# A change to a kernel

A Trainium2 kernel in raw Bass. Each change is traced through the code before it is run; then its result is given, and at the end why.

## The inputs

From the reference program:

~~~python
kernel_name = 'mk_gps_d1_gnn_r8_c30f04'
~~~

The reference program's inputs, by name, type and shape:

~~~text
x: float32 [1250, 512]
src: int32 [20000]
dst: int32 [20000]
L0_gnn_eps: float32 []
L0_gnn_W1: float32 [512, 1024]
L0_gnn_b1: float32 [1024]
L0_gnn_g1: float32 [1024]
L0_gnn_be1: float32 [1024]
L0_gnn_W2: float32 [1024, 512]
L0_gnn_b2: float32 [512]
L0_gnn_g2: float32 [512]
L0_gnn_be2: float32 [512]
L0_mix_Wq: float32 [512, 512]
L0_mix_bq: float32 [512]
L0_mix_Wk: float32 [512, 512]
L0_mix_bk: float32 [512]
L0_mix_Wv: float32 [512, 512]
L0_mix_bv: float32 [512]
L0_mix_Wp: float32 [512, 512]
L0_mix_bp: float32 [512]
L0_ffn_hash_proj: float32 [4, 512, 64]
L0_ffn_W1: float32 [64, 512, 256]
L0_ffn_W2: float32 [64, 256, 512]
~~~

## The kernel

This version passes the check below. Parts that the changes do not touch are left out, as marked.

~~~python
import concourse.bass as bass
from concourse import mybir
from contextlib import ExitStack
import math
F32 = mybir.dt.float32
I32 = mybir.dt.int32
U32 = mybir.dt.uint32
BF16 = mybir.dt.bfloat16
F16 = mybir.dt.float16
F32R = mybir.dt.float32r
ALU = mybir.AluOpType
ACT = mybir.ActivationFunctionType
AX = mybir.AxisListType
N = 1250
NT = 10
D = 512
HID = 1024
NE = 20000
ET = 157
WIN = 28
WMAX, KSLOT = 44, 960
OHG = 4
SPREAD = 15
BATCH = [(0, 1), (1, 3), (3, 6), (6, 10)]
NX, NY = 6, 4
CH = [(0, 418), (418, 416), (834, 416)]
NEXP = 64
CAP = 156
FILL = 10
def rows(i):
    return min(128, N - 128 * i)
def window(t, m):
    a, b = 128 * t, min(128 * (t + m), NE)
    sigma = math.sqrt(128 * m) * N * max(a + b, 256) / (NE * NE)
    return 2 * math.ceil((N * (b * b - a * a) / (NE * NE) + 2 + 6 * sigma) / 2)
def edge_groups():
    best, pick = [0.0] * (ET + 1), [None] * ET
    for t in reversed(range(ET)):
        for m in range(1, min(4, ET - t) + 1):
            w = window(t, m)
            work = m * (33 + w) + 2 * (16 + w) + (best[t + m])
            if w <= WMAX and 5 * m * w <= KSLOT // 2 and (pick[t] is None or work < best[t]):
                best[t], pick[t] = work, (t, m, w)
    out, t = [], 0
    while t < ET:
        out.append(pick[t])
        t += pick[t][1]
    return out
GRP = edge_groups()
NG = len(GRP)
def front_schedule():
    due = []
    def at(t, *step):
        due.append((t, len(due), step))
# ... lines 55 to 132 left out
LATE = 3
GROUPS = [(0, 4), (4, 8), (8, NT)]
ARGMAX = [(0, 3), (3, 6), (6, 8), (8, NT)]
def route_order():
    order = [("lgp", i) for i in range(5)]
    for i in range(NT):
        order += [("lgp", i)] if i >= 5 else []
        order += [("lgt", i), ("lgc", i)]
        order += [("am", q) for q, (_, e) in enumerate(ARGMAX) if e == i + 1]
    for i in range(NT):
        order += [("rt", i), ("xac", i)]
    return order + [("pick",)]
def bank_plan(order):
    filled, plan = [0] * 8, {}
    def fill(key, *banks):
        for b in banks:
            filled[b] += 1
        plan[key] = [(b, filled[b]) for b in banks]
# ... lines 151 to 203 left out
def expert_order():
    order = [("tr", 0)]
    for r in range(32):
        order += [("tr", r + 1)] if r + 1 < 32 else []
        order.append(("up", r))
        order += [("down", r - 1)] if r >= 2 else []
        order.append(("hid", r))
        order += [("down", 0)] if r == 0 else []
    return order + [("down", 31)]
def eviction_order():
    order = expert_order()
    for r in range(32 - LATE, 31):
        order.remove(("down", r))
        order.insert(order.index(("hid", r + 1)) + 1, ("down", r))
    return order
def gnn_mix_moe(nc, x_in, edg_in, chk_in, wcol_in, low_in, w1g, w2g, wqkvp, hp_in, vec_in, brow_in, cst_in, we_in, out):
    xn_d = nc.dram_tensor("xn_rows", [N, D], F32, kind="Internal").ap()
    xx_d = nc.dram_tensor("xx_rows", [N, D], F32, kind="Internal").ap()
    y_d = nc.dram_tensor("y_rows", [2 * N, D], F32, kind="Internal").ap()
    with ExitStack() as ctx:
        def sb(name, shape, dt=F32):
            return ctx.enter_context(nc.sbuf_tensor(name, shape, dt))
        def sem(name):
            return ctx.enter_context(nc.semaphore("s_" + name))
        mm, transpose = nc.tensor.matmul, nc.tensor.transpose
        V, A, G = nc.vector, nc.scalar, nc.gpsimd
        SPLIT, END = 20240, 44204
        cuts = [0, 5000, 10000, SPLIT, 27896, 32896, 36992, END]
        with ExitStack() as names:
            ROUND = [names.enter_context(nc.sbuf_tensor(f"ROUND_{q}", [128, cuts[q + 1] - cuts[q]], F32R))
                     for q in range(len(cuts) - 1)]
        BIG1 = sb("BIG1", [128, SPLIT])
        BIG2 = sb("BIG2", [128, END - SPLIT])
        def big(first, size):
            return BIG1[:, first:first + size] if first < SPLIT else BIG2[:, first - SPLIT:first - SPLIT + size]
        def rounded(first, size):
            q = max(k for k in range(len(ROUND)) if cuts[k] <= first)
            return ROUND[q][:, first - cuts[q]:first - cuts[q] + size]
        def by(ap, k):
            return ap.rearrange("p (k n) -> p k n", k=k)
        XA = sb("XA", [128, NT, D])
        CST = sb("CST", [128, 743])
        VEC = sb("VEC", [128, 45])
        XG4 = sb("XG4", [128, D])
        KSUM = sb("KSUM", [128, D])
        KVB = sb("KVB", [128, 4, 128])
        KSB = sb("KSB", [128, 4, 128])
        KS32 = sb("KS32", [128, 4, 32])
        EDG = sb("EDG", [128, 2, ET], I32)
        LOROW = sb("LOROW", [1, NG], I32)
        FLAG = sb("FLAG", [1, 4])
        FLAGI = sb("FLAGI", [1, 4], I32)
        EST = sb("EST", [128, 4])
        DC = sb("DC", [128, 2])
        IC = sb("IC", [128, 2], I32)
        ST = sb("ST", [128, NT, 6])
        MV = sb("MV", [128, NT, 2])
        RR = sb("RR", [128, NT])
        NM = sb("NM", [128, NT])
        RP1 = sb("RP1", [128, NT])
        BST = sb("BST", [128, 2, 3, 6])
        BMV = sb("BMV", [128, 2, 8])
        NBQ = sb("NBQ", [128, 4])
        BQ1 = sb("BQ1", [128, 4])
        OPE = sb("OPE", [128, 1])
        EPS = sb("EPS", [128, 1])
        TRIB = sb("TRIB", [128, 128], BF16)
        ONEB = sb("ONEB", [128, 128], BF16)
        TIDX = sb("TIDX", [128, 32], I32)
        SCIDX = sb("SCIDX", [128, 32], I32)
        PS = ctx.enter_context(nc.psum_tensor("PS", [128, 8, 512], F32))
        IDN = CST[:, 0:128]
        TRI = CST[:, 128:256]
        IOTA = CST[:, 256:544]
        BD = CST[:, 544:672]
        VAL = CST[:, 672:682]
        AID = CST[:, 682:702]
        ONE = CST[:, 742:743]
        b1, g1, be1 = VEC[:, 0:8], VEC[:, 8:16], VEC[:, 16:24]
        b2, g2, be2, bq = VEC[:, 24:28], VEC[:, 28:32], VEC[:, 32:36], VEC[:, 36:40]
        bv = VEC[:, 41:45]
        XT0, XN0, AT0, QT0, KK0, TM0, RW0, BR0, OH0 = 0, 10000, 20240, 27896, 32896, 34944, 36992, 41088, 42112
        XT, HTL, HTH = by(big(XT0, 5000), 4), by(rounded(XT0, 5000), 4), by(rounded(XT0 + 5000, 5000), 4)
        HTHf = HTH.bitcast(F32)
        XN, XNL, XNH = by(big(XN0, 5120), NT), by(rounded(XN0, 5120), NT), by(rounded(XN0 + 5120, 5120), NT)
        XNHf, XNLf = XNH.bitcast(F32), XNL.bitcast(F32)
        AT16 = by(big(AT0, 6250).bitcast(F16), NT)
        ATR = [rounded(AT0 + 6400 + 418 * s, 418) for s in range(3)]
        QT = by(big(QT0, 5000), 4)
        QZL, QZH = by(rounded(QT0, 5000), 4), by(rounded(RW0, 5000), 4)
        QZHf = QZH.bitcast(F32)
        GTS = by(big(KK0, 2048), 4)
        TMP = by(big(TM0, 2048), 4)
        WV = by(big(TM0, 2048), 4)
        WK, WQ = by(big(RW0, 2048), 4), by(big(RW0 + 2048, 2048), 4)
        PHI = [TMP[:, 0, :], TMP[:, 2, :], big(KK0, 512), big(KK0 + 512, 512)]
        BK, BP = big(BR0, 512), KSB[:, :, :].rearrange("p r e -> p (r e)")
        KEYOH = by(big(XT0 + 5000, OHG * KSLOT // 2).bitcast(F16), OHG)
        SRCOH = big(XT0 + 7240, OHG * 256).bitcast(F16).rearrange("p (g m w) -> p g m w", g=OHG, m=4)
        KEYF, SMF, NSM = (big(XT0 + 8264 + ET * q, ET) for q in range(3))
        IOTA16 = big(XT0 + 5000 + OHG * KSLOT // 2, NT * WMAX // 2).bitcast(F16)
        DIF = by(big(XT0 + 8884, 512).bitcast(F16), 8)
        WP = by(big(OH0, 2048), 4)
        CHK, WCOL = by(big(KK0, 2 * ET).bitcast(I32), 2), big(KK0 + 3 * ET, ET)
        SELB = big(XT0 + 9868, 128)
        KBI, REL, ORD = (big(XT0 + 9396 + ET * q, ET) for q in range(3))
        FRWi = big(KK0 + 2 * ET, ET)[0:1, :].bitcast(I32)
        ZR = [XG4[:, 0:418], KVB[:, :, :].rearrange("p r e -> p (r e)")[:, 0:418], XG4[:, 0:418]]
        ML, MH = by(rounded(AT0, 2048), 4), by(rounded(AT0 + 2048, 2048), 4)
        MHf = MH.bitcast(F32)
        W1, W1L, W1H = by(big(XN0, 4096), 8), by(rounded(XN0, 4096), 8), by(rounded(XN0 + 4096, 4096), 8)
        W1Hf = W1H.bitcast(F32)
        W2AT = [KK0 + 2048 * t for t in range(4)]
        W2, W2L, W2H = ([by(f(a + d, 1024), 8) for a in W2AT] for f, d in ((big, 1024), (rounded, 1024), (rounded, 0)))
        H1AT = [QT0 + N * t for t in range(4)] + [AT0 + N * t for t in range(4)]
        H1, H1L = [big(a, N) for a in H1AT], [rounded(a, N) for a in H1AT]
        H1HAT = [AT0 + 4 * N, AT0 + 5 * N, BR0, BR0 + N, SPLIT - N, 10124, 10124 + N, 10124 + 2 * N]
        H1H = [rounded(a, N) for a in H1HAT]
        H1Hf = [a.bitcast(F32) for a in H1H]
        H2 = by(big(XT0, 5000), 4)
        HPX = by(big(XT0 + 5000, 1028), 4)
        HP = HPX[:, :, 0:256]
        ZERO = KVB[:, :, :].rearrange("p r e -> p (r e)")
        XNF = XN
        GXW = big(TM0, 512)
        OHW = big(TM0 + 512, 256)
        IOTAW = IOTA[:, 0:250]
        TM2 = by(big(41088, 2048), 4)
        RB = big(43136, 1024)
        RT = big(XT0, 4608)
        LG = big(41232, 2560).rearrange("p (a e) -> p a e", a=4 * NT)
        WIN1, WIN2 = (big(43792 + 160 * q, 160).rearrange("p (i a b) -> p i a b", i=NT, a=4) for q in range(2))
        IOTB, REV = big(44112, 32).bitcast(BF16), big(44144, 32).bitcast(BF16)
        AHL = big(44176, 20).bitcast(BF16)
        AHI, ALO = AHL[:, 0:20], AHL[:, 20:40]
        S1 = big(18316, 1924)
        off = [0]
        def scr(n):
            off[0] += n
            return S1[:, off[0] - n:off[0]]
        IOTAQ = scr(64).bitcast(F16)
        BEFORE = scr(16).rearrange("p (a b) -> p a b", a=4)
        SAME = scr(20)
        MX, IR, RANK = scr(40), scr(40), scr(40)
        PICK = scr(80).rearrange("p (i k h) -> p i k h", i=NT, k=2)
        REST = scr(20)
        SEL = scr(10).bitcast(BF16)
        SELI, ODDI = scr(20).bitcast(I32), scr(20).bitcast(I32)
        ODD, SIGN, BASE, PAIR = scr(20), scr(20), scr(20), scr(20)
        RAW, POSf, QS = scr(20), scr(20), scr(20)
        NM2, RSTD, VHX = scr(NT), scr(32), scr(32)
        BSX = scr(12).rearrange("p (j a) -> p j a", j=2)
        MVX = scr(4).rearrange("p (j a) -> p j a", j=2)
        SHX, NWT = scr(2).bitcast(I32), scr(2)
        FIRST = scr(1)
        QP = scr(10).bitcast(F16)
        OHS = scr(320).bitcast(BF16).rearrange("p (i e) -> p i e", i=NT)
        EQB = scr(768).bitcast(BF16).rearrange("p (a e) -> p a e", e=NEXP)
        OHE = RT[:, 0:640].bitcast(BF16).rearrange("p (i k e) -> p i k e", i=NT, k=2)
        PRD = RT[:, 640:1920].rearrange("p (i k e) -> p i k e", i=NT, k=2)
        LQ = RT[:, 1920:3200].bitcast(BF16).rearrange("p (a q) -> p a q", a=20)
        RP, RPH, RPL = (RT[:, 3200 + 320 * q:3520 + 320 * q].bitcast(BF16).rearrange("p (a r) -> p a r", a=20)
                        for q in range(3))
        VIDX = RT[:, 4200:4264].rearrange("p (a r) -> p a r", a=2)
        XG = [TM2[:, 0, :], TM2[:, 1, :], TM2[:, 2, :], XG4[:, :], big(4608, D), big(5120, D)]
        HG = S1[:, 900:1412].rearrange("p (s d) -> p s d", s=2)
        HT = TM2[:, 3, :].rearrange("p (s d) -> p s d", s=2)
        XTT = [a[:, :, :].rearrange("p r e -> p (r e)") for a in (KSB, KVB)]
        YS = [RB[:, 0:512], RB[:, 512:1024], KSUM[:, :], big(4096, D)]
        YL = big(20240, 10240).rearrange("p (i a d) -> p i a d", i=NT, a=2)
        HOT = by(rounded(KK0, 1250 * LATE), LATE)
        YHI, YLO = (by(rounded(36992 + 512 * LATE * q, 512 * LATE), LATE) for q in range(2))
        LTK, LTQ = big(36992 + 1024 * LATE, LATE), by(big(36992 + 1025 * LATE, 5 * LATE), LATE)
        yv = y_d.rearrange("(t a) d -> t a d", a=2)
        ring = [big(q, 2048) for q in [6028, 8076, 14220, 16268, *W2AT, 10124, 12172, *range(20240, 30481, 2048)]]
        ring += [XA[:, 4 * q:4 * q + 4, :].rearrange("p i d -> p (i d)") for q in range(2)]
        ring += [big(0, 2048), big(2048, 2048)]
        NR = len(ring)
        NPR = NR // 2
        HALVED = [NPR, 31]
        def slot(e):
            return e if e < NR else slot(2 * ((e - NR) // 2) + (e - NR) % 2)
        order = front_schedule()
        plan = bank_plan(order)
        ro = expert_order()
        def at_of(key):
            return plan[key][0]
        full = [sem(f"full{b}") for b in range(8)]
        moved = [sem(f"moved{b}") for b in range(8)]
        sd_row = [sem(f"d_row{i}") for i in range(NT)]
        sd_edg, sd_cst, sd_vec, sd_brow, sd_w1, sd_hp, sd_yz, sd_out = (
            sem("d_" + n) for n in ("edg", "cst", "vec", "brow", "w1", "hp", "yz", "out"))
        sd_w2 = [sem(f"d_w2{q}") for q in range(2)]
        sd_w = {n: sem("d_w" + n) for n in "kvqp"}
        sd_we = [sem(f"d_we{q}") for q in range(NPR)]
        sd_half, sd_xal = sem("d_half"), sem("d_xal")
        sd_xx = [sem(f"d_xx{g}") for g in range(len(GROUPS))]
        sd_xg = [sem(f"d_xg{q}") for q in range(NX)]
        sd_ys = [sem(f"d_ys{q}") for q in range(NY)]
        (s_pool, s_key, s_dif, s_oh, s_soa, s_sod, s_koh, s_st, s_sq, s_rr, s_xn, s_xh, s_xl, s_res0, s_kr, s_ke,
         s_phi, s_ksum, s_g, s_ope, s_qr, s_qe, s_q, s_atr, s_agg, s_hth, s_htl, s_qz, s_qzl,
         s_kvt, s_mh) = (
            sem(n) for n in ("pool", "key", "dif", "oh", "soa", "sod", "koh", "st", "sq", "rr", "xn", "xh", "xl", "res0",
                             "kr", "ke", "phi", "ksum", "g", "ope", "qr", "qe", "q", "atr",
                             "agg", "hth", "htl", "qz", "qzl", "kvt", "mh"))
        s_hot, s_xz = sem("hot"), sem("xz")
        (s_link, s_w1h, s_w1s, s_w2s, s_nv, s_ns, s_nb, s_relu, s_h1h, s_h1s, s_xst, s_rstd, s_nm, s_sel, s_par, s_lgz, s_ohs, s_lq,
         s_tidx, s_res, s_most) = (
            sem(n) for n in ("link", "w1h", "w1s", "w2s", "nv", "ns", "nb", "relu", "h1h", "h1s", "xst", "rstd", "nm", "sel",
                             "par", "lgz", "ohs", "lq", "tidx", "res", "most"))
        fu = {n: sem("fu_" + n) for n in
              ("load", "idx", "w", "row", "xt", "xc", "up", "gelu", "down", "yc", "sc", "xg", "ys", "hid", "dve", "tab", "end", "nrm", "fin", "drop", "dy")}
        ra = {n: sem("ra_" + n) for n in ("one", "sum", "end", "x", "t", "u", "s")}
        ra.update({n: fu[n] for n in ("idx", "row", "dve")})
        M2 = CAP - 64
        EX = big(20240, 2048)
        L2 = big(22288, 20 * M2).rearrange("p (a q) -> p a q", a=20)
        R2F = big(24336, 20 * NEXP).rearrange("p (a e) -> p a e", a=20)
        V2 = big(26384, NEXP)[0:M2, :]
        V3 = big(26448, NEXP)[0:M2, :]
        T2 = big(26512, NEXP)[0:M2, :].bitcast(I32)
        S2 = big(26576, NEXP)[0:M2, :].bitcast(I32)
        XRAW = big(26660, D)[0:M2, :]
        DROP, DIDX = big(27172, 20), big(27192, 20).bitcast(I32)
        IT, IS = big(26640, 1)[0:M2, :].bitcast(I32), big(26641, 1)[0:M2, :].bitcast(I32)
        DSTC, SRCC = EDG[:, 1, :], EDG[:, 0, :]
        NKEY = {"key": 1, "bad": 2, "flag": 3}
        TILES = [0] + [t + m for t, m, _ in GRP]
        SRC_ON_ACT = [g % 3 != 0 for g in range(NG)]
        def stored(sems, last, n):
            return [(sems[q % n], 16 * (q // n + 1)) for q in range(max(0, last - n + 1), last + 1)]
        LAST = [(31 - LATE - q) // NY + 1 for q in range(NY)]
        def conv_free(j):
            if j % NT == NT - 1:
                b, use = plan["agg", j // NT][3]
                return full[b], use
            return s_agg, (j // NT) * (NT - 1) + j % NT + 1
        def end_of_experts(eng):
            b, use = at_of(("down", 31))
            eng.wait_ge(full[b], use)
            for sm, value in stored(sd_ys, 31 - LATE, NY):
                eng.wait_ge(sm, value)
        def tensor(pe):
            def products(o, ah, al, bh, bl, first, last):
                mm(o, ah, bh, start=first, stop=False)
                mm(o, ah, bl, start=False, stop=False)
                return mm(o, al, bh, start=False, stop=last)
            def bank(key):
                b, use = at_of(key)
                if use > 1:
                    pe.wait_ge(moved[b], use - 1)
                return b, use
            for step in order:
# ... lines 457 to 523 left out
                elif kind == "z":
# ... lines 525 to 530 left out
                    for r in range(4):
                        ins = mm(PS[32 * r:32 * r + 32, b, 0:w], KS32[:, r, :], QT[:, r, o:o + w], start=True, stop=True)
                    ins.then_inc(full[b], 1)
                elif kind == "flag":
# ... lines 535 to 537 left out
                elif kind == "agg":
# ... lines 539 to 544 left out
                    for f4 in range(4):
                        b, use = plan["agg", c][f4]
                        f = slice(128 * f4, 128 * f4 + 128)
                        if i == 0:
                            pe.wait_ge(moved[b], use - 1)
                        mm(PS[:, b, 0:w], XNH[0:n, i, f], ATR[j % 3][0:n, 0:w], start=(i == 0), stop=False)
                        ins = mm(PS[:, b, 0:w], XNL[0:n, i, f], ATR[j % 3][0:n, 0:w], start=False, stop=(i == NT - 1))
                        if i == NT - 1:
                            ins.then_inc(full[b], 1)
# ... lines 554 to 612 left out
            def rows_of_x(f):
                pe.wait_ge(s_res0, NT)
                for g, (a, e) in enumerate(GROUPS):
                    b, use = bank(("xat", f, g))
                    for i in range(a, e):
                        ins = transpose(PS[:, b, 128 * (i - a):128 * (i - a) + rows(i)], XA[0:rows(i), i, 128 * f:128 * f + 128],
                                        IDN[0:rows(i), 0:rows(i)])
                    ins.then_inc(full[b], 1)
# ... lines 621 to 670 left out
            b, use = bank("below0")
            mm(PS[:, b, 0:512], TRIB[:, :], OHS[:, 0:8, :], start=True, stop=False)
            for q in range(1, 8):
                ins = mm(PS[:, b, 64 * q:512], ONEB[:, :], OHS[:, 0:8 - q, :], start=False, stop=(q == 7))
            ins.then_inc(full[b], 1)
            b, use = bank("below1")
            mm(PS[:, b, 0:128], TRIB[:, :], OHS[:, 8:10, :], start=True, stop=False)
            for q in range(1, 9):
                mm(PS[:, b, 0:128], ONEB[:, :], OHS[:, 8 - q:10 - q, :], start=False, stop=False)
            mm(PS[:, b, 64:128], ONEB[:, :], OHS[:, 0, :], start=False, stop=True).then_inc(full[b], 1)
            b, use = bank("slots")
            pe.wait_ge(s_par, 6)
            for j in range(20):
                if j % 10 == 0:
                    pe.wait_ge(s_lq, j // 10 + 1)
                mm(PS[:, b, 0:32], LQ[:, j, :], RPH[:, j, :], start=(j == 0), stop=False)
                ins = mm(PS[:, b, 0:32], LQ[:, j, :], RPL[:, j, :], start=False, stop=(j == 19))
            ins.then_inc(full[b], 1)
            b, use = at_of("most")
# ... lines 690 to 696 left out
            for step in ro:
# ... lines 698 to 704 left out
                elif kind == "up":
# ... lines 706 to 711 left out
                    for k in range(4):
                        for j in range(2):
                            buf = ring[slot(2 * r + j)]
                            ins = mm(PS[64 * j:64 * j + 64, b, 0:256], XTT[s][:, 128 * k + 64 * j:128 * k + 64 * j + 64],
                                     buf[:, 256 * k:256 * k + 256], start=(k == 0), stop=(k == 3))
# ... lines 717 to 721 left out
                else:
# ... lines 723 to 726 left out
                    for f2 in range(2):
                        for j in range(2):
                            buf = ring[slot(2 * r + j)]
                            ins = mm(PS[64 * j:64 * j + 64, b, :], HT[:, s, 128 * f2 + 64 * j:128 * f2 + 64 * j + 64],
                                     buf[:, 1024 + 512 * f2:1024 + 512 * f2 + 512], start=(f2 == 0), stop=(f2 == 1))
# ... lines 732 to 737 left out
            for i in range(NT + 1):
                for j, ts in ((i, range(LATE - 1)), (i - 1, range(LATE - 1, LATE))):
                    if 0 <= j < NT:
                        n, (b, use) = rows(j), at_of(("fin", j))
                        for t in ts:
# ... lines 743 to 746 left out
                            if j == 0:
                                pe.wait_ge(s_hot, t + 1)
                                bd, ud = at_of(("down", 32 - LATE + t))
                                pe.wait_ge(moved[bd], ud)
                            mm(PS[0:n, b, :], HOT[:, t, 128 * j:128 * j + n], YHI[:, t, :], start=(t == 0), stop=False)
                            ins = mm(PS[0:n, b, :], HOT[:, t, 128 * j:128 * j + n], YLO[:, t, :], start=False,
                                     stop=(t == LATE - 1))
                        if j < i:
                            ins.then_inc(full[b], 1)
        def vector(dve):
            done = [0]
            def link(ins):
                done[0] += 1
                ins.then_inc(s_link, 1)
                dve.wait_ge(s_link, done[0])
            KBIi, SMIi = KBI.bitcast(I32), ORD.bitcast(I32)
            dve.wait_ge(sd_cst, 16)
            V.tensor_copy(IOTA16[:, 0:288], IOTA)
            V.tensor_scalar(IOTA16[:, 288:NT * WMAX], IOTA[:, 0:NT * WMAX - 288], 288.0, None, ALU.add).then_inc(s_oh, 1)
            dve.wait_ge(s_pool, 1)
            for step in order:
# ... lines 768 to 778 left out
                elif kind == "prep":
# ... lines 780 to 783 left out
                    link(V.scalar_tensor_tensor(REL, REL, float(WIN), WCOL, ALU.add, ALU.subtract))
                    V.tensor_reduce(EST[:, 0:1], REL[:, 0:ET - 1], AX.X, ALU.max)
                    link(V.tensor_copy(EST[0:32, 2:3], REL[0:32, ET - 1:ET]))
                    V.tensor_tensor(KBI[0:1, 0:ET - SPREAD], FRWi[:, SPREAD:ET], FRWi[:, 0:ET - SPREAD], ALU.subtract)
                    link(V.tensor_tensor(EST[:, 0:1], EST[:, 0:1], EST[:, 2:3], ALU.max))
                    V.scalar_tensor_tensor(EST[:, 0:1], EST[:, 1:2], -1000.0, EST[:, 0:1], ALU.mult,
                                           ALU.max).then_inc(s_key, 1)
                    link(V.tensor_reduce(FLAG[0:1, 2:3], KBI[0:1, 0:ET - SPREAD], AX.X, ALU.min))
                    V.tensor_scalar(FLAG[0:1, 3:4], FLAG[0:1, 2:3], -1000.0, 1000.0, ALU.mult, ALU.add)
                    dve.wait_ge(sd_vec, 16)
# ... lines 794 to 823 left out
                elif kind == "ksc":
                    (b, use), (b2, use2) = plan[("ks",)]
                    dve.wait_ge(full[b2], use2)
                    V.tensor_copy(KSUM[:, :], PS[:, b, :]).then_inc(moved[b], 1)
                    V.tensor_tensor(KS32[:, :, :], BD[:, 48:80].unsqueeze(1).broadcast_to([128, 4, 32]),
                                    PS[:, b2, 0:4].unsqueeze(2).broadcast_to([128, 4, 32]), ALU.mult).then_inc(moved[b2], 1)
                elif kind == "oh":
# ... lines 831 to 945 left out
            def residual(i):
                n, (b, use) = rows(i), at_of(("p", i))
                dve.wait_ge(moved[b], use)
                V.scalar_tensor_tensor(XA[0:n, i, :], XA[0:n, i, :], NM[0:n, i:i + 1], BP[0:n, :], ALU.add,
                                       ALU.add).then_inc(s_res0, 1)
            def norm(t, s, m, key, buf, gam, bet):
                for c, (o, w) in enumerate(CH):
                    b, use = at_of((*key, c))
                    dve.wait_ge(moved[b], use)
                    ins = V.bn_stats(BST[:, s, c, :], buf[:, o:o + w])
                    if c == 2:
                        link(ins)
                link(V.bn_aggr(m[:, 0:2], BST[:, s, :, :].rearrange("p c k -> p (c k)")))
                V.tensor_scalar(m[:, 2:3], m[:, 1:2], 1e-5, None, ALU.add).then_inc(s_nv, 1)
                dve.wait_ge(s_ns, t + 1)
# ... lines 961 to 981 left out
            def add_x(f):
                for g, (a, e) in enumerate(GROUPS):
                    o, w = 128 * a, min(128 * e, N) - 128 * a
                    b, use = at_of(("xat", f, g))
                    dve.wait_ge(full[b], use)
                    dve.wait_ge(s_relu, 9 + f if f < 3 else 12 + g)
                    V.tensor_tensor(H2[:, f, o:o + w], H2[:, f, o:o + w], PS[:, b, 0:w], ALU.add).then_inc(moved[b], 1)
# ... lines 989 to 1087 left out
            def spread(p):
                for j in range(2):
                    r = 2 * p + j
                    dve.wait_ge(sd_xg[r % NX], 16 * (r // NX + 1))
                    V.bn_stats(BSX[:, j, :], XG[r % NX]).then_inc(s_xst, 1)
                    dve.wait_ge(s_xst, r + 1)
                    ins = V.bn_aggr(MVX[:, j, :], BSX[:, j, :])
                link(ins)
                link(V.tensor_scalar(VHX[:, 2 * p:2 * p + 2], MVX[:, :, 1], 1e-5, 0.5, ALU.add, ALU.mult))
            def root(p):
                v, y = VHX[:, 2 * p:2 * p + 2], RSTD[:, 2 * p:2 * p + 2]
                link(V.tensor_scalar(SHX, v.bitcast(I32), 1, None, ALU.arith_shift_right))
                link(V.tensor_scalar(y.bitcast(I32), SHX, -1.0, float(0x5f3759df - 2 ** 22 - 2 ** 31), ALU.mult, ALU.add))
                for q in range(3):
                    link(V.tensor_tensor(NWT, y, y, ALU.mult))
                    link(V.tensor_tensor(NWT, NWT, v, ALU.mult))
                    ins = V.scalar_tensor_tensor(y, NWT, 1.5, y, ALU.subtract, ALU.mult)
                    if q < 2:
                        link(ins)
                ins.then_inc(s_rstd, 1)
            spread(0)
            root(0)
            for step in eviction_order():
# ... lines 1111 to 1123 left out
                elif kind == "down":
                    dve.wait_ge(full[b], use)
                    t = r - (32 - LATE)
                    if r >= NY:
                        dve.wait_ge(sd_ys[r % NY], 16 * min(r // NY, LAST[r % NY]))
# ... lines 1129 to 1133 left out
                    else:
                        V.tensor_tensor(YS[r % NY], PS[:, b, :], XG[r % NX], ALU.add).then_inc(moved[b], 1)
                    if r == 31 - 2 * LATE:
                        link(V.tensor_copy(LTK, TIDX[:, 32 - LATE:32]))
                        link(V.scalar_tensor_tensor(LTQ, IOTA[:, 0:5].unsqueeze(1).broadcast_to([128, LATE, 5]), -250.0,
                                                    LTK.unsqueeze(2).broadcast_to([128, LATE, 5]), ALU.mult, ALU.add))
                    if 32 - 2 * LATE <= r < 32 - LATE:
                        t = r - (32 - 2 * LATE)
                        V.tensor_tensor(HOT[:, t, :].rearrange("p (q w) -> p q w", q=5),
                                        IOTA[:, 0:250].unsqueeze(1).broadcast_to([128, 5, 250]),
                                        LTQ[:, t, :].unsqueeze(2).broadcast_to([128, 5, 250]), ALU.is_equal).then_inc(s_hot, 1)
            dve.wait_ge(s_res, 1)
            most = dve.value_load(FLAGI[0:1, 1:2], min_val=0, max_val=2 * N)
# ... lines 1147 to 1272 left out
            def norm(t, m, buf):
                act.wait_ge(s_nv, t + 1)
                A.activation(m[:, 3:4], m[:, 2:3], ACT.Sqrt).then_inc(s_ns, 1)
                act.wait_ge(s_nb, t + 1)
                for a, e in GROUPS if t == 11 else [(0, NT)]:
                    part = buf[:, 128 * a:min(128 * e, N)]
                    A.activation(part, part, ACT.Relu, bias=m[:, 7:8], scale=m[:, 5:6]).then_inc(s_relu, 1)
# ... lines 1280 to 1344 left out
        def gpsimd(pool):
# ... lines 1346 to 1374 left out
            def gather_pair(r):
                G.indirect_dma_start(out=XG[r % NX], out_offset=None, in_=xx_d[:, :],
                                     in_offset=bass.IndirectOffsetOnAxis(ap=TIDX[:, r:r + 1], axis=0),
                                     bounds_check=N - 1, oob_is_err=False).then_inc(sd_xg[r % NX], 16)
            def scatter_pair(r):
                b, use = at_of(("down", r))
                pool.wait_ge(moved[b], use)
                G.indirect_dma_start(out=y_d[:, :], out_offset=bass.IndirectOffsetOnAxis(ap=SCIDX[:, r:r + 1], axis=0),
                                     in_=YS[r % NY], in_offset=None, bounds_check=2 * N - 1,
                                     oob_is_err=False).then_inc(sd_ys[r % NY], 16)
            step = [0]
            def chain(ins):
                step[0] += 1
                ins.then_inc(s_par, 1)
                pool.wait_ge(s_par, step[0])
# ... lines 1390 to 1407 left out
            for r in range(32):
                if r + NX < 32:
                    b, use = at_of(("down", r))
                    pool.wait_ge(moved[b], use)
                    late = r + NX - (32 - LATE)
                    if late >= 0:
                        G.memset(XG[r % NX], 0.0).then_inc(s_xz, 1)
                        pool.wait_ge(s_xz, late + 1)
                    gather_pair(r + NX)
                if r != 1 and r - 1 <= 31 - LATE:
                    scatter_pair(max(r - 1, 0))
            pool.wait_ge(s_res, 1)
            most = pool.value_load(FLAGI[0:1, 1:2], min_val=0, max_val=2 * N)
            with pool.If(most >= 64):
                end_of_experts(pool)
                full_pool(pool)
        def sync(sp):
            def load_expert(e):
                sp.dma_start(ring[slot(e)], we_in[e]).then_inc(sd_we[e // 2 % NPR], 16)
            def load_half(e, h):
                sp.dma_start(ring[slot(e)][:, 1024 * h:1024 * h + 1024],
                             we_in[e][:, 1024 * h:1024 * h + 1024]).then_inc(sd_we[e // 2 % NPR] if h else sd_half, 16)
            sp.dma_start(EDG[:, :, :], edg_in.rearrange("p (a t) -> p a t", a=2)).then_inc(sd_edg, 16)
            sp.dma_start(WCOL, wcol_in[:, :]).then_inc(sd_edg, 16)
            sp.dma_start(CHK[:, 0:2, :], chk_in.rearrange("p (a t) -> p a t", a=2)).then_inc(sd_edg, 16)
            for i in range(NT):
                n = rows(i)
                sp.dma_start(XA[0:n, i, :], x_in[128 * i:128 * i + n, :]).then_inc(sd_row[i], 16)
                if i == 2:
                    sp.dma_start(LOROW[:, :], low_in[:, 0:NG]).then_inc(sd_edg, 16)
                    sp.dma_start(FRWi, low_in[:, NG:NG + ET]).then_inc(sd_edg, 16)
            sp.wait_ge(s_q, 12)
            sp.dma_start(WV, wqkvp[1].rearrange("(k p) n -> p k n", p=128)).then_inc(sd_w["v"], 16)
            sp.wait_ge(s_key, NKEY["flag"])
            for b, use in plan["agg", 2]:
                sp.wait_ge(full[b], use)
            far = sp.value_load(FLAGI[0:1, 0:1], min_val=0, max_val=2000)
            with sp.If(far >= WIN):
                wide_sp(sp)
            sp.dma_start(big(XN0, 4096), w1g[:, :]).then_inc(sd_w1, 16)
            b, use = at_of(("kvt",))
            sp.wait_ge(full[b], use)
            for t in range(4):
                if t == 2:
                    b, use = at_of(("p", NT - 1))
                    sp.wait_ge(full[b], use)
                sp.dma_start(W2[t], w2g.rearrange("(k p) (t n) -> t p k n", p=128, t=4)[t]).then_inc(sd_w2[t // 2], 16)
            sp.wait_ge(s_pool, 5)
            for i in range(20):
                n = min(128, 2 * N - 128 * i)
                sp.dma_start(y_d[128 * i:128 * i + n, :], ZERO[0:n, :]).then_inc(sd_yz, 16)
            b, use = at_of(("h1", 7, 2))
            sp.wait_ge(full[b], use)
            sp.dma_start(HP, hp_in.rearrange("(k p) n -> p k n", p=128)).then_inc(sd_hp, 16)
            for e in range(4):
                load_expert(e)
            for t in range(4):
                b, use = at_of(("h2", t, 2))
                sp.wait_ge(full[b], use)
                load_expert(4 + t)
            for e in range(8, NR - 4):
                load_expert(e)
            for q in range(2):
                sp.wait_ge(sd_xx[q], 64)
                load_expert(NR - 4 + q)
            sp.wait_ge(sd_xg[0], 16)
            for e in range(NR - 2, NR):
                load_expert(e)
            for r in range(NPR, 32):
                if r == NPR:
                    b, use = at_of(("up", 0))
                    sp.wait_ge(full[b], use)
                    load_half(2 * r, 0)
                    load_half(2 * r + 1, 0)
                b, use = at_of(("down", r - NPR))
                sp.wait_ge(full[b], use)
                if r in HALVED:
                    for h in range(0 if r > NPR else 1, 2):
                        load_half(2 * r, h)
                        load_half(2 * r + 1, h)
                else:
                    load_expert(2 * r)
                    load_expert(2 * r + 1)
            sp.wait_ge(s_res, 1)
            most = sp.value_load(FLAGI[0:1, 1:2], min_val=0, max_val=2 * N)
            with sp.If(most >= 64):
                end_of_experts(sp)
                full_sp(sp)
            for sm, value in stored(sd_ys, 31 - LATE, NY):
                sp.wait_ge(sm, value)
            for i in range(NT):
                n = rows(i)
                sp.dma_start(YL[0:n, i, :, :], yv[128 * i:128 * i + n, :, :]).then_inc(sd_row[i], 16)
        def wide_dve(eng):
            n = [0]
            def link(ins):
                n[0] += 1
                ins.then_inc(ra["dve"], 1)
                eng.wait_ge(ra["dve"], n[0])
            for i in range(NT):
                m = rows(i)
                V.tensor_tensor(XNF[0:m, i, :], XNLf[0:m, i, :], XNHf[0:m, i, :], ALU.add).then_inc(ra["x"], 1)
            for i in range(NT):
                m = rows(i)
                pv = PS[:, 4 + i % 2, :].rearrange("p (k n) -> p k n", k=4)[:, :, 0:m]
                eng.wait_ge(ra["t"], i + 1)
                V.tensor_scalar(XT[:, :, 128 * i:128 * i + m], pv, OPE[:, 0:1], None, ALU.mult).then_inc(ra["u"], 1)
            eng.wait_ge(ra["u"], NT)
            with eng.Fori(0, ET) as i:
                n[0] = 0
                link(V.tensor_copy(DC[:, 0:1], DSTC[:, bass.ds(i, 1)]))
# ... lines 1519 to 1533 left out
        def wide_sp(eng):
            for i in range(NT):
                m = rows(i)
                eng.wait_ge(ra["x"], i + 1)
                eng.dma_start(xn_d[128 * i:128 * i + m, :], XNF[0:m, i, :]).then_inc(ra["s"], 16)
            eng.wait_ge(ra["s"], 16 * NT)
            eng.wait_ge(ra["end"], 1)
        def wide_pool(eng):
            eng.wait_ge(ra["s"], 16 * NT)
            with eng.Fori(0, ET):
                eng.wait_ge(ra["idx"], 1)
                eng.sem_clear(ra["idx"])
                G.indirect_dma_start(out=GXW, out_offset=None, in_=xn_d[:, :],
                                     in_offset=bass.IndirectOffsetOnAxis(ap=IC[:, 0:1], axis=0)).then_inc(fu["xg"], 16)
                eng.drain().then_inc(ra["row"], 1)
        def wide_pe(eng):
# ... lines 1550 to 1557 left out
            eng.wait_ge(ra["u"], NT)
            with eng.Fori(0, ET):
                eng.wait_ge(ra["row"], 1)
                eng.sem_clear(ra["row"])
# ... lines 1562 to 1570 left out
        def take(eng, name, value):
            eng.wait_ge(fu[name], value)
            eng.sem_clear(fu[name])
        def full_dve(eng):
            n = [0]
            def link(ins):
                n[0] += 1
                ins.then_inc(fu["dve"], 1)
                eng.wait_ge(fu["dve"], n[0])
# ... lines 1580 to 1590 left out
            link(V.tensor_scalar(V3, V2, 1.0, -1.0, ALU.max, ALU.add))
            link(V.tensor_copy(T2, V3))
            link(V.tensor_scalar(T2, T2, 1, None, ALU.arith_shift_right))
            link(V.tensor_scalar(V3, V2, 0.5, 8192.0, ALU.is_lt, ALU.mult))
            link(V.scalar_tensor_tensor(V3, V2, -1.0, V3, ALU.add, ALU.add))
            link(V.tensor_copy(S2, V3))
            eng.sem_clear(fu["dve"])
            with eng.Fori(0, NEXP) as e:
                n[0] = 0
                link(V.tensor_copy(IT, T2[:, bass.ds(e, 1)]))
                link(V.tensor_copy(IS, S2[:, bass.ds(e, 1)]))
                eng.sem_clear(fu["dve"])
                V.memset(DC[:, 0:1], 0.0).then_inc(fu["load"], 1)
                V.memset(DC[:, 1:2], 0.0).then_inc(fu["idx"], 1)
                take(eng, "row", 1)
                n[0] = 0
                link(V.bn_stats(BSX[0:M2, 0, :], XG[0][0:M2, :]))
                link(V.bn_aggr(MVX[0:M2, 0, :], BSX[0:M2, 0, :]))
                v, y, sh, t = VHX[0:M2, 0:1], RSTD[0:M2, 0:1], SHX[0:M2, 0:1], NWT[0:M2, 0:1]
                link(V.tensor_scalar(v, MVX[0:M2, 0, 1:2], 1e-5, 0.5, ALU.add, ALU.mult))
                link(V.tensor_scalar(sh, v.bitcast(I32), 1, None, ALU.arith_shift_right))
                link(V.tensor_scalar(y.bitcast(I32), sh, -1.0, float(0x5f3759df - 2 ** 22 - 2 ** 31), ALU.mult, ALU.add))
                for q in range(3):
                    link(V.tensor_tensor(t, y, y, ALU.mult))
                    link(V.tensor_tensor(t, t, v, ALU.mult))
                    link(V.scalar_tensor_tensor(y, t, 1.5, y, ALU.subtract, ALU.mult))
                link(V.tensor_copy(XRAW, XG[0][0:M2, :]))
                eng.sem_clear(fu["dve"])
                V.tensor_scalar(XG[0][0:M2, :], XG[0][0:M2, :], y, None, ALU.mult).then_inc(fu["nrm"], 1)
                take(eng, "xt", 1)
                V.tensor_copy(XTT[0][:, :].rearrange("p (k n) -> p k n", k=4)[:, :, 0:M2],
                              PS[:, 0, :].rearrange("p (k n) -> p k n", k=4)[:, :, 0:M2]).then_inc(fu["xc"], 1)
                take(eng, "down", 1)
                V.tensor_tensor(YS[0][0:M2, :], PS[0:M2, 4, :], XRAW, ALU.add).then_inc(fu["yc"], 1)
                take(eng, "sc", 1)
            V.memset(DC[:, 0:1], 0.0).then_inc(fu["fin"], 1)
            V.memset(DC[:, 1:2], 0.0).then_inc(fu["end"], 1)
        def full_pool(eng):
            eng.wait_ge(fu["drop"], 1)
            eng.wait_ge(sd_xal, 32)
            for q in range(20):
                n = rows(q // 2)
                G.indirect_dma_start(out=y_d[:, :], out_offset=bass.IndirectOffsetOnAxis(ap=DIDX[0:n, q:q + 1], axis=0),
                                     in_=XA[0:n, q // 2, :], in_offset=None, bounds_check=2 * N - 1,
                                     oob_is_err=False).then_inc(fu["dy"], 16)
            with eng.Fori(0, NEXP):
                take(eng, "idx", 1)
                G.indirect_dma_start(out=XG[0][0:M2, :], out_offset=None, in_=xx_d[:, :],
                                     in_offset=bass.IndirectOffsetOnAxis(ap=IT, axis=0)).then_inc(fu["xg"], 16)
                eng.drain().then_inc(fu["row"], 1)
                take(eng, "yc", 1)
                G.indirect_dma_start(out=y_d[:, :], out_offset=bass.IndirectOffsetOnAxis(ap=IS, axis=0),
                                     in_=YS[0][0:M2, :], in_offset=None, bounds_check=2 * N - 1,
                                     oob_is_err=False).then_inc(fu["ys"], 16)
                eng.drain().then_inc(fu["sc"], 1)
        def full_sp(eng):
            for q in range(2):
                eng.dma_start(XA[:, 4 * q:4 * q + 4, :],
                              xx_d[512 * q:512 * q + 512, :].rearrange("(i p) d -> p i d", p=128)).then_inc(sd_xal, 16)
            with eng.Fori(0, NEXP) as e:
                take(eng, "load", 1)
                eng.dma_start(EX[:, :], we_in[bass.ds(e, 1), :, :].rearrange("a p n -> (a p) n")).then_inc(fu["w"], 16)
            take(eng, "end", 1)
            eng.wait_ge(fu["dy"], 16 * 20)
        def full_act(eng):
            with eng.Fori(0, NEXP):
                take(eng, "gelu", 1)
                A.activation(HT[:, 0, 0:2 * M2], PS[:, 2, 0:2 * M2], ACT.Gelu).then_inc(fu["hid"], 1)
        def full_pe(eng):
            take(eng, "tab", 1)
            for j in range(20):
                last = mm(PS[0:M2, 0, 0:NEXP], L2[:, j, :], R2F[:, j, :], start=(j == 0), stop=(j == 19))
            last.then_inc(fu["up"], 1)
            with eng.Fori(0, NEXP):
                take(eng, "nrm", 1)
                for k in range(4):
                    last = nc.tensor.transpose(PS[:, 0, 128 * k:128 * k + M2], XG[0][0:M2, 128 * k:128 * k + 128],
                                               IDN[0:M2, 0:M2])
                last.then_inc(fu["xt"], 1)
                take(eng, "xc", 1)
                take(eng, "w", 16)
                for f2 in range(2):
                    for k in range(4):
                        last = mm(PS[:, 2, M2 * f2:M2 * f2 + M2], EX[:, 256 * k + 128 * f2:256 * k + 128 * f2 + 128],
                                  XTT[0][:, 128 * k:128 * k + M2], start=(k == 0), stop=(k == 3))
# ... lines 1676 to 1688 left out
def constants(np):
    c = np.zeros((128, 871), np.float32)
    p = np.arange(128)
    c[:, 0:128] = np.eye(128)
    c[:, 128:256] = p[:, None] < p[None, :]
    c[:, 256:544] = np.arange(288)[None, :]
    c[:, 544:672] = (p[:, None] // 64) == (p[None, :] // 64)
    c[:, 742] = 1
    c[:, 743:871] = p[:, None] % 32 == 16 * (p[None, :] // 64)
    for i in range(NT):
        c[:, 672 + i] = 64 - 1000 * ((128 * i + p) >= N)
        for k in range(2):
            v = 2 * (128 * i + p) + k + 1
            c[:, 682 + 2 * i + k] = v
            c[:, 702 + 2 * i + k] = v // 16 * 16
            c[:, 722 + 2 * i + k] = v % 16
    return c
def kernel(**inputs):
    import numpy as np
    import concourse.bacc as _bacc
    from concourse import mybir as _mybir
    from concourse.bass_utils import run_bass_kernel_spmd as _run
    g = {k: np.asarray(v) for k, v in inputs.items()}
    def tiles(a):
        return a.reshape(ET, 128).T
    pad = ET * 128 - NE
    src = np.pad(g["src"], (0, pad))
    dst = np.pad(g["dst"], (0, pad), constant_values=65536)
    nxt = np.pad(np.append(g["dst"][1:], g["dst"][-1:]), (0, pad), constant_values=65536)
    low = np.zeros((1, NG + ET), g["dst"].dtype)
    lob = np.zeros((128, ET), g["dst"].dtype)
    wcol = np.zeros((128, ET), np.float32)
    for q, (t, m, w) in enumerate(GRP):
        low[0, q] = min(dst[128 * t], N - w)
        lob[:, t:t + m] = low[0, q]
        wcol[:, t:t + m] = w
    low[0, NG:] = dst[::128]
    def cols(a):
        return a.reshape(-1, 128).T
    vec = np.concatenate([cols(g["L0_gnn_b1"]), cols(g["L0_gnn_g1"]), cols(g["L0_gnn_be1"]), cols(g["L0_gnn_b2"]),
                          cols(g["L0_gnn_g2"]), cols(g["L0_gnn_be2"]), cols(g["L0_mix_bq"]),
                          np.broadcast_to(g["L0_gnn_eps"].reshape(1, 1), (128, 1)), cols(g["L0_mix_bv"])], axis=1)
    brow = np.concatenate([np.broadcast_to(g[k][None, :], (128, D)) for k in ("L0_mix_bk", "L0_mix_bp")],
                          axis=1)
    we = np.concatenate([
        g["L0_ffn_W1"].reshape(NEXP, 4, 128, 256).transpose(0, 2, 1, 3).reshape(NEXP, 128, 1024),
        g["L0_ffn_W2"].reshape(NEXP, 2, 128, 512).transpose(0, 2, 1, 3).reshape(NEXP, 128, 1024)], axis=2)
    arrays = {
        "x": g["x"], "edg": np.concatenate([tiles(src), tiles(dst)], axis=1),
        "chk": np.concatenate([tiles(nxt), lob], axis=1), "wcol": wcol, "low": low,
        "w1g": g["L0_gnn_W1"].reshape(4, 128, 8, 128).transpose(1, 2, 0, 3).reshape(128, 4096), "w2g": g["L0_gnn_W2"],
        "wqkvp": np.stack([g["L0_mix_Wk"], g["L0_mix_Wv"], g["L0_mix_Wq"], g["L0_mix_Wp"]]),
        "hp": g["L0_ffn_hash_proj"].transpose(1, 0, 2).reshape(D, 256),
        "vec": vec, "brow": brow, "cst": constants(np), "we": we,
    }
    nc = _bacc.Bacc("TRN2", target_bir_lowering=False, num_devices=1)
    ins, args = {}, []
    for name, a in arrays.items():
        a = np.ascontiguousarray(a)
        ins[f"in_{name}"] = a
        args.append(nc.dram_tensor(f"in_{name}", a.shape, _mybir.dt.from_np(a.dtype), kind="ExternalInput").ap())
    out = nc.dram_tensor("out_0", (N, D), _mybir.dt.float32, kind="ExternalOutput").ap()
    gnn_mix_moe(nc, *args, out)
    r = _run(nc, [ins], core_ids=[0])
    return r.results[0]["out_0"]
~~~

## The check

Each version is built for the chip and then run in the instruction-level simulator with its race detector on. The run must end, and the outputs must be finite and agree with the reference within bounds. A version can fail by a data race, a semaphore race, a deadlock, NaN or inf, wrong values, a read of memory that it has not written, or a refusal by the build. The simulator fills memory that was never written with NaN and refuses most reads of bytes that still belong to an earlier tile.

## Change 1, to the kernel above

~~~diff
--- before.py
+++ after.py
@@ -248,8 +248,9 @@
         KSUM = sb("KSUM", [128, D])
         KVB = sb("KVB", [128, 4, 128])
         KSB = sb("KSB", [128, 4, 128])
-        KS32 = sb("KS32", [128, 4, 32])
-        EDG = sb("EDG", [128, 2, ET], I32)
+        EXTRA = sb("EXTRA", [128, 4096])
+        KS32 = by(EXTRA[:, 2048:2176], 4)
+        EDG = by(EXTRA[:, 2176:2176 + 2 * ET].bitcast(I32), 2)
         LOROW = sb("LOROW", [1, NG], I32)
         FLAG = sb("FLAG", [1, 4])
         FLAGI = sb("FLAGI", [1, 4], I32)
@@ -373,9 +374,11 @@
         YL = big(20240, 10240).rearrange("p (i a d) -> p i a d", i=NT, a=2)
         HOT = by(rounded(KK0, 1250 * LATE), LATE)
         YHI, YLO = (by(rounded(36992 + 512 * LATE * q, 512 * LATE), LATE) for q in range(2))
-        LTK, LTQ = big(36992 + 1024 * LATE, LATE), by(big(36992 + 1025 * LATE, 5 * LATE), LATE)
+        LT = BST[:, :, :, :].rearrange("p s c k -> p (s c k)")
+        LTK, LTQ = LT[:, 0:LATE], by(LT[:, LATE:6 * LATE], LATE)
         yv = y_d.rearrange("(t a) d -> t a d", a=2)
-        ring = [big(q, 2048) for q in [6028, 8076, 14220, 16268, *W2AT, 10124, 12172, *range(20240, 30481, 2048)]]
+        ring = [EXTRA[:, 2048 * q:2048 * q + 2048] for q in range(2)]
+        ring += [big(q, 2048) for q in [6028, 8076, 14220, 16268, *W2AT, 10124, 12172, *range(20240, 30481, 2048)]]
         ring += [XA[:, 4 * q:4 * q + 4, :].rearrange("p i d -> p (i d)") for q in range(2)]
         ring += [big(0, 2048), big(2048, 2048)]
         NR = len(ring)
@@ -1449,6 +1452,8 @@
             sp.wait_ge(full[b], use)
             for t in range(4):
                 if t == 2:
+                    for e in range(2):
+                        load_expert(e)
                     b, use = at_of(("p", NT - 1))
                     sp.wait_ge(full[b], use)
                 sp.dma_start(W2[t], w2g.rearrange("(k p) (t n) -> t p k n", p=128, t=4)[t]).then_inc(sd_w2[t // 2], 16)
@@ -1459,13 +1464,13 @@
             b, use = at_of(("h1", 7, 2))
             sp.wait_ge(full[b], use)
             sp.dma_start(HP, hp_in.rearrange("(k p) n -> p k n", p=128)).then_inc(sd_hp, 16)
-            for e in range(4):
+            for e in range(2, 6):
                 load_expert(e)
             for t in range(4):
                 b, use = at_of(("h2", t, 2))
                 sp.wait_ge(full[b], use)
-                load_expert(4 + t)
-            for e in range(8, NR - 4):
+                load_expert(6 + t)
+            for e in range(10, NR - 4):
                 load_expert(e)
             for q in range(2):
                 sp.wait_ge(sd_xx[q], 64)
@@ -1630,6 +1635,8 @@
             eng.wait_ge(sd_xal, 32)
             for q in range(20):
                 n = rows(q // 2)
+                if q >= 8:
+                    eng.wait_ge(fu["dy"], 16 * (q - 7))
                 G.indirect_dma_start(out=y_d[:, :], out_offset=bass.IndirectOffsetOnAxis(ap=DIDX[0:n, q:q + 1], axis=0),
                                      in_=XA[0:n, q // 2, :], in_offset=None, bounds_check=2 * N - 1,
                                      oob_is_err=False).then_inc(fu["dy"], 16)
@@ -1741,7 +1748,7 @@
         "hp": g["L0_ffn_hash_proj"].transpose(1, 0, 2).reshape(D, 256),
         "vec": vec, "brow": brow, "cst": constants(np), "we": we,
     }
-    nc = _bacc.Bacc("TRN2", target_bir_lowering=False, num_devices=1)
+    nc = _bacc.Bacc("TRN2", target_bir_lowering=False, num_devices=1, dynamic_dma_scratch_size=2048)
     ins, args = {}, []
     for name, a in arrays.items():
         a = np.ascontiguousarray(a)
~~~

### Trace

1. The hunks, in order.
 - Hunk 1: `KS32` and `EDG` stop being tensors of their own. They become views of a new `EXTRA` [128, 4096], columns 2048-2176 and 2176-2490.
 - Hunk 2: `LTK` and `LTQ` move from `big(36992 + 1024 * LATE, ...)` to `BST`. `ring` gains two slots at its head, both in `EXTRA`, so `NR`, `NPR`, `slot`, `sd_we` and `HALVED` change.
 - Hunk 3: `load_expert(0)` and `load_expert(1)` are issued inside the W2 loop at t == 2.
 - Hunk 4: the other first loads are renumbered 2-5, 6-9, 10..NR-5.
 - Hunk 5: `full_pool` waits on `fu["dy"]` from q = 8.
 - Hunk 6: `dynamic_dma_scratch_size=2048`.

2. Space, for hunks 1 and 6, in bytes per partition.
 - BIG1 is 80960 and BIG2 is 95856. XA is 20480, CST 2972, VEC 180. XG4, KSUM, KVB and KSB make 8192.
 - The small tensors FLAG to SCIDX make 1520. EXTRA is 16384. The sum is 226544, plus LOROW at 4·NG.
 - `edge_groups` is partly left out. Its window rule allows m = 4 for about a quarter of the tiles, then 3, then 2, then 1, and the least work picks smaller groups for some, so NG is near 70 and LOROW near 280. The total is then about 226810.
 - The Trainium skill's SBUF page gives 224 KiB active, which is 229376, less the descriptor scratch. If the new argument sets that scratch to 2048 bytes per partition, 227328 remain.
 - Rounding the small tensors to 32 bytes adds about 350. The sum fits by under 200 bytes, so a small risk stays here, and no refusal is shown.

3. Views in hunk 1. `KS32[:, r, :]` has 32 contiguous fp32 columns, as before. `EDG` is a bitcast of 314 columns, viewed as (2, 157). The `sd_edg` DMA still writes it with the same shape, and `ksc` still writes `KS32`. Every name is written before it is read, and the dtypes are unchanged.

4. `LT` in hunk 2. `BST` holds 2·3·6 = 36 columns. `LT[:, 0:3]` and `LT[:, 3:18]` fit, and the latter divides by 3 into [3, 5]. BST's users in view are the `bn_stats` and `bn_aggr` of `norm`, earlier on the same engine and closed by `link`. The LTK write comes at r == 25, on that same queue. This closes.

5. Are experts 0 and 1 loaded over live KS32 or EDG?
 - Slot 1 is EXTRA 2048-4096, which covers both. The load follows `sp.wait_ge(full[b], use)` for `("kvt",)`.
 - KS32's reader is the "z" matmul on PE. Whether every z step precedes kvt lies in `front_schedule`, which is left out.
 - Printed lines lean towards yes. z needs only QT and the key sums, while WV is loaded only after `sp.wait_ge(s_q, 12)`. ZR[1] also shares KVB's bytes, which fits z coming before KVB is formed.
 - EDG's late readers, `DSTC` and `SRCC`, are in the wide path, and `wide_sp` waits `ra["end"]` before SP goes on. The question stays open only for the unseen order.

6. The new ring. The base list has 4 + 4 + 2 + 6 + 2 + 2 = 20 slots, since `range(20240, 30481, 2048)` yields 20240, 22288, 24336, 26384, 28432 and 30480. NR becomes 22 and NPR becomes 11. The pairs are:
 - 0: EXTRA
 - 1: 6028, 8076
 - 2: 14220, 16268
 - 3: 32896, 34944
 - 4: 36992, 39040
 - 5: 10124, 12172
 - 6: 20240, 22288
 - 7: 24336, 26384
 - 8: 28432, 30480
 - 9: XA
 - 10: 0, 2048

 `slot` reduces r modulo 11. For e = 58 (r = 29), 58 → 36 → 14, which is 24336. Formerly r was reduced modulo 10.

7. First loads in hunk 4. Experts 2-5 go to 6028, 8076, 14220 and 16268, as 0-3 did. Experts 6-9 go to the four W2AT places after `h2` t, as 4-7 did. Experts 10-17 go to 10124 up to 30480. Experts 18, 19 take XA after `sd_xx`, and 20, 21 take 0 and 2048 after `sd_xg[0]`. Every base slot keeps its guard.

8. Reloads. For r = 11 SP waits up 0, loads the two first halves, then waits down 0 for the second halves. For r = 12 it waits down 1; for r = 31 it waits down 20, whose pair is 9, the pair r = 31 takes. The counts agree: for r = 11, half 0 posts to `sd_half` and half 1 to `sd_we[0]`, and for r = 31 the halves post to `sd_half` and `sd_we[9]`. PE's matching waits are left out.

9. Late scratch over the ring. HOT (32896-36646) is written from r = 26 on, and pair 3's last user is r = 25. DVE has waited `full` of down 26, and the TensorE page says matmuls complete in program order, so down 25 is finished. YHI and YLO (36992-40064) lie in pair 4, last used at r = 26, and belong to down 29-31. The old LTK place, 40064, would have been written at r = 25 under r = 26's weights, which explains the move. These close.

10. The other late reuse is `YL = big(20240, 10240)`, columns 20240-30480. The last users of pairs 6, 7 and 8 are now r = 28, 29 and 30. With the old ring (pairs 5, 6, 7 modulo 10) they were r = 25, 26 and 27. What orders the YL load?
 - SP runs `for sm, value in stored(sd_ys, 31 - LATE, NY): sp.wait_ge(sm, value)`, with 31 - LATE = 28. That covers scatters 25-28.
 - Then `sp.dma_start(YL[0:n, i, :, :], yv[...])` writes at 20240 + 1024·i. Trips i = 0-3 hit pair 6, i = 4-7 hit 24336-28432 (experts 58 and 59), and i = 8, 9 hit 28432-30480 (expert 60).
 - Scatter 28 waits only `moved` of down 28. That proves down 28 done, hence r = 28's weights dead and i = 0-3 safe.

11. Are down 29, up 30 and down 30 ordered before it by another route?
 - In `expert_order`, up 29 precedes down 28, while up 30, down 29, up 31 and down 30 follow it on PE.
 - `eviction_order` moves the evictions of 29 and 30 later still, so the DVE eviction of 28 has waited for neither.
 - SP's last load wait is down 20. Its only other wait is `s_res`, whose setter is left out. The conditional branch after that wait still calls `end_of_experts(sp)`, which waits down 31, so `s_res` is not treated as the end of the experts.
 - In the normal branch (most < 64) nothing shown makes SP wait for down 29 or down 30, which read columns 1024-2047 of each 2048-column slot. For r = 29 these are 25360-26384 and 27408-28432, inside trips i = 5 and i = 7. For r = 30 they include 29456-30480, trip i = 9.
 - So the DMA write and the PE read of one SBUF range have no ordering.

12. Hunk 5. At q = 8 the wait is 16, and at q = 19 it is 192. The increments are 16 per DMA and `full_sp` waits the final 320, so no hang follows. As several DMAs share `fu["dy"]`, an intermediate value does not name a finished DMA, but only when the full path runs.

13. Weighing. The unordered YL load against expert weights 29 and 30 exists on the normal path whatever the order in step 5, and comes from the new ring, which takes the slots under `YL` from pairs 5, 6, 7 modulo 10 to pairs 6, 7, 8 modulo 11. The space margin of step 2 and the unseen z order of step 5 are only possible faults. Forecast: the race detector reports SP's YL DMA writing 24336-30480 while PE's down 29 and 30 may still read it.

Verdict before the run: it fails with a data race (chance of passing: 8 in 100).

### Result

The version failed with a data race.

~~~text
RaceCondition: Single-core race (core 0)
WRITE(BIG2) without proper synchronization with prior op READ(BIG2) which is PE instruction #2057, but this WRITE is only synchronized with PE instructions through #2042. The current op is SDMA packets on HWDGE queue of SP (qSPDynamicHW) engines 0,1,2,3,4,5,6,7,8,9,10,11,12,13,14,15 (#115 on engine 0).
Prior Instruction I-8180 :  PE Matmult wait:S[s_moved7]>=29 out=[dt.float32@PS_set+2560:[[4096, 64], [1, 512]]] in=[dt.float32@BIG2_set+5120:[[23964, 128], [1, 512]], dt.float32@BIG2_set+22640:[[23964, 128], [1, 64]]] start_tensor_calc=True stop_tensor_calc=False tile_size=(128, 64) tile_position=(0, 0) 
Current Instruction I-283 :  SP DMACopy out=[dt.float32@BIG2_set+5120:[[23964, 128], [1, 1024]]] in=[dt.float32@y_rows_set+655360:[[1024, 128], [1, 1024]]] queue=qSPDynamicHW mode=Copy oob_is_err=True cce_op=AluOpType.bypass single_packet=False ant_dge_precooked=True  update:S[s_d_row5]+=16
~~~

## Trying a fix

Step 11 found this fault. The SP write at BIG2_set+5120, with s_d_row5, is trip i = 5 at column 25360. PE #2057 is a down 29 matmul reading expert 58 there; SP is ordered only through PE #2042. Trips 8 and 9 lack down 30 likewise.

~~~diff
--- before.py
+++ after.py
@@ -1503,4 +1503,7 @@
             for i in range(NT):
                 n = rows(i)
+                if i in (4, 8):
+                    b, use = at_of(("down", 29 if i == 4 else 30))
+                    sp.wait_ge(full[b], use)
                 sp.dma_start(YL[0:n, i, :, :], yv[128 * i:128 * i + n, :, :]).then_inc(sd_row[i], 16)
         def wide_dve(eng):
~~~

The waits for down 29 before trip 4 and down 30 before trip 8 cover the weights of experts 58, 59 and 60; up 30 precedes down 30 on PE. Trips 0 to 3 already follow down 28. No printed expert step waits for YL, so a deadlock is unlikely, and no space is added. What remains is the left-out tail, which could hide another late reuse of a shifted slot. Chance of passing: 87 in 100.

The patched version passed the check.

The run confirms that the two waits order trips 4 to 9 behind their readers and cause no deadlock; the patched version was not run on a chip. It cures the fault and keeps the whole change. The sentence "Trips 8 and 9 lack down 30 likewise" holds for trip 9 alone. Trip 8 writes 28432-29456, which up 30 reads, and up 30 precedes down 29 on PE, so the wait for down 30 could stand before trip 9. The first wait could stand before trip 5, since up 29 precedes down 28 on PE. Another place to mend is the `ring` order.

## Why change 1 failed

A DMA may overwrite weights only after a wait that implies their last matmul. The rule comes from the code and the message. Before the change the pairs under `YL` were last used at r = 25-27, so the waits on `stored(sd_ys, 31 - LATE, NY)`, which imply down 28, sufficed. A chip could be harmed too: by the Trainium skill (architecture page) engines are ordered only by semaphores.

The trace in hindsight. The forecast was right, and by the real cause. Steps 10 and 11 decided it.

Step 13 is too wide in "24336-30480 while PE's down 29 and 30 may still read it": those read only 25360-26384, 27408-28432 and 29456-30480 there. It also leaves out up 30, which follows down 28 on PE in `expert_order` and reads 28432-29456.

Step 2 is false in "`edge_groups` is partly left out": `window` and `edge_groups` are printed whole, so NG could have been counted and not estimated. Step 5 rested on left-out lines, the unseen z order. The patched version keeps `EXTRA`, its early load and the scratch size, so its pass settles the space and that order in the check. The message also shows that the `s_res` wait did not order down 29 before the load.

To carry over. When the number or the order of a ring's slots changes, recompute each slot's last user. Compare it with the waits that guard every later reuse of those bytes, such as a final load that waits only for an earlier round.
